# A change to a kernel

A Trainium2 kernel in raw Bass. Each change is traced through the code before it is run; then its result is given, and at the end why.

## The inputs

From the reference program:

~~~python
kernel_name = 'mk_perceiver_d1_seqx_r8_8704a6'
~~~

The reference program's inputs, by name, type and shape:

~~~text
x: float32 [1, 64, 256]
ctx_2048: float32 [1, 6272, 256]
L0_xattn_Wq: float32 [256, 256]
L0_xattn_Wk: float32 [256, 256]
L0_xattn_Wv: float32 [256, 256]
L0_attn_wq_codes: float32 [256, 2048]
L0_attn_wq_scales: float32 [8, 2048]
L0_attn_bq: float32 [2048]
L0_attn_wk_codes: float32 [256, 2048]
L0_attn_wk_scales: float32 [8, 2048]
L0_attn_bk: float32 [2048]
L0_attn_wv_codes: float32 [256, 2048]
L0_attn_wv_scales: float32 [8, 2048]
L0_attn_bv: float32 [2048]
L0_attn_wo_codes: float32 [2048, 256]
L0_attn_wo_scales: float32 [64, 256]
L0_attn_bo: float32 [256]
L0_ffn_gate_w: float32 [8, 256]
L0_ffn_gate_bias: float32 [8]
L0_ffn_shared_gw: float32 [704, 256]
L0_ffn_shared_dw: float32 [256, 352]
L0_ffn_up_w: float32 [8, 352, 256]
L0_ffn_down_w: float32 [8, 256, 176]
~~~

## The kernel

This version passes the check below. Parts that the changes do not touch are left out, as marked.

~~~python
from contextlib import ExitStack
import concourse.bass as bass
from concourse import mybir
F32 = mybir.dt.float32
F32R = mybir.dt.float32r
F16 = mybir.dt.float16
U32 = mybir.dt.uint32
ACT = mybir.ActivationFunctionType
ALU = mybir.AluOpType
AX_X = mybir.AxisListType.X
P = 128
N = 64
D = 256
DC = D // P
M = 6272
T = M // P
XH, XD = 32, 8
PAIRS = XH // 2
TERMS = 3
ROWS = TERMS * XD
RT = P // 2
PR = 2 * ROWS
KC = PAIRS * RT // P
VW = XD + 1
CT = 32
CG = P // CT
TRIO = 3
GROUPS = ((0, 0, TRIO), (TRIO * CG, TRIO, TRIO), (2 * TRIO * CG, 2 * TRIO, 2))
POS = XH // CG
HALF = N * XH // 2
SH, SD = 16, 128
HJ = SH // 2
HB = HJ // 2
FEAT = SH * SD
QB = 32
WS = 1024
RING = 2
NSL = DC * FEAT // WS
NB = D // QB
NQKV = 3 * NSL
UNITS = 4 * NSL
E, TOPK, H, HS = 8, 2, 176, 352
HC = H // 2
NR = E // 2 + 1
HID = NR * H
NK = -(-HID // P)
HR = HID - (NK - 1) * P
U = 8
PROJ, KV, TR, PV = 5, 4, 3, -1
FIRST, LAST = -(PROJ + 1), T - PV
HEAD = KV
LOOP0 = 1 - PV
ITERS = (T - PROJ - 1 - LOOP0) // U
LOOP1 = LOOP0 + ITERS * U
LAG = 7
LEAD, DEQ0, DEQ = 4, 0, 3
LN_EPS, RMS_EPS = 1e-5, 1e-6
class Tile:
    def __init__(self, i, c):
        self.i, self.c = i, c
    def ahead(self, k):
        return Tile(self.i, self.c + k)
    def exists(self):
        return self.i is not None or 0 <= self.c < T
    def slot(self, n):
        return self.c % n
    def count(self, per=1, plus=0):
        at = per * self.c + plus
        if self.i is None:
            return at if at > 0 else None
        return self.i * (U * per) + at
    def landed(self):
        n = (self.c // 4 + 1) * 16
        return n if self.i is None else self.i * (16 * U // 4) + n
def steps(engine, body, after):
    for c in range(FIRST, LOOP0):
        body(Tile(None, c))
        if c in after:
            after[c]()
    with engine.Fori(0, ITERS) as i:
        for j in range(U):
            body(Tile(i, LOOP0 + j))
    for c in range(LOOP1, LAST + 1):
        body(Tile(None, c))
def wait(engine, semaphore, count):
    if count is not None:
        engine.wait_ge(semaphore, count)
def perceiver(nc, x, ctx_t, xwq, xwkv, codes, scales, wo_scales, qkv_bias, bo, gate_w, gate_bias,
              up_w, down_w, eye, expert_ids, pair_heads, out):
    with ExitStack() as stack:
        def sb(name, shape, dt=F32):
            return stack.enter_context(nc.sbuf_tensor(name, shape, dt))
        def sem(name):
            return stack.enter_context(nc.semaphore(name))
        once = {}
        def ready(name):
            if name not in once:
                once[name] = sem(name)
            return once[name]
# ... lines 100 to 102 left out
        eps_rms = sb("eps_rms", [P, 1])
# ... lines 104 to 120 left out
        ctx_lo = sb("ctx_lo", [P, 2, DC, P], F32R)
        k_sq = sb("k_sq", [P, 2, D])
        k_ss = sb("k_ss", [P, 2, XH])
        k_ln = sb("k_ln", [P, 2, XH])
        k_r = sb("k_r", [P, 2, XH])
        k_n = sb("k_n", [P, 2, D])
        k12 = sb("k12", [P, 4, PAIRS, RT], F16)
        v_sb = sb("v_sb", [P, 8, XH, VW])
        kT = sb("kT", [P, 4, KC, P], F16)
        q_blk = sb("q_blk", [P, KC, 2, N], F16)
        blk_mask = sb("blk_mask", [P, 2])
        zeros = sb("zeros", [P, 512], F16)
        room = sb("room", [P, 4 * HALF])
        probs = room[:, 0:4 * HALF].rearrange("p (s h n) -> p s h n", s=2, h=2)
        hT = sb("hT", [P, DC, N])
        row_sum = sb("row_sum", [P, 1])
        spread = sb("spread", [P, P])
        bn = sb("bn", [P, 6])
        mv = sb("mv", [P, 2])
        mv_twin = sb("mv_twin", [P, 2])
        var = sb("var", [P, 4])
        root = sb("root", [P, 1])
        rs = sb("rs", [P, 1])
        q_f = sb("q_f", [N, D])
        q_sq = sb("q_sq", [N, D])
        q_ss = sb("q_ss", [N, 3, XH])
        q_n = sb("q_n", [N, D])
        q_room = sb("q_room", [N, PAIRS, RT], F16)
        o_sb = sb("o_sb", [P, POS, N])
        o_den = sb("o_den", [P, XH // DC])
        o_cat = sb("o_cat", [P, XH // DC, XD])
        x1 = sb("x1", [P, P])
        x1b = sb("x1b", [P, P])
        x2 = sb("x2", [P, P])
        qk_sb = room[:, 0:FEAT].rearrange("p (w s n) -> p w s n", w=2, s=2)
        v_tok = room[:, FEAT:FEAT + 1024]
        pT = room[:, 3072:3584].rearrange("p (i m) -> p i m", m=P)
        s_p = room[:, 3584:4096].rearrange("p (i b k) -> p i b k", b=2, k=N)
# ... lines 159 to 174 left out
        g_we = sb("g_we", [P, E // 2])
        sig, act_g = (room[:, k * HID:(k + 1) * HID].rearrange("p (r n) -> p r n", n=H) for k in range(2))
        hid = room[:, 2 * HID:3 * HID]
        heT = room[:, 3 * HID:3 * HID + NK * P].rearrange("p (i m) -> p i m", m=P)
        ps = stack.enter_context(nc.psum_tensor("ps", [P, 8, 512], F32))
        ps_scores = [ps[:, 0:2, :], ps[:, 2:4, :]]
        ps_kv = [ps[:, 4, :], ps[:, 5, :]]
        ps_o = [ps[:, 6, 0:2 * TRIO * N], ps[:, 7, 0:2 * N]]
        ps_oT = ps[:, 0, 0:XH // DC * VW].rearrange("p (r v) -> p r v", v=VW)
        ps_qk = [[ps[:, 0, :], ps[:, 2, :]], [ps[:, 1, :], ps[:, 3, :]]]
        ps_qkT = [[ps[:, 6, :], ps[:, 0, :]], [ps[:, 7, :], ps[:, 1, :]]]
        ps_v = [ps[:, 4, :], ps[:, 5, :]]
        ps_s = [ps[:, 2 + s, 0:2 * P] for s in range(2)]
        ps_pT = [ps[:, 6 + s, 0:2 * P] for s in range(2)]
        ps_oTh = [[ps[:, 2 * s + b, 0:HB * N].rearrange("p (j n) -> p j n", n=N) for b in range(2)] for s in range(2)]
        ps_turned = ps[:, 5, 0:P]
        ps_wo, ps_down, ps_gate = ps[:, 7, 0:P], ps[:, 6, 0:P], ps[:, 7, 0:E]
        ps_hT = [ps[:, bank, 0:P] for bank in (5, 7, 0, 1)]
        ctx_in = [sem(f"ctx_in{k}") for k in range(4)]
        ctx_hi_done, ctx_lo_done = sem("ctx_hi_done"), sem("ctx_lo_done")
        kv_mm, sq_done, ss_done = sem("kv_mm"), sem("sq_done"), sem("ss_done")
        ln_done, r_done, kn_done = sem("ln_done"), sem("r_done"), sem("kn_done")
        k1_done, k2_done, v_done = sem("k1_done"), sem("k2_done"), sem("v_done")
        keys_in = [sem(f"keys_in{k}") for k in range(4)]
        scores_mm, exp_done, pv_done = sem("scores_mm"), sem("exp_done"), sem("pv_done")
        codes_in = [sem(f"codes_in{k}") for k in range(RING)]
        scales_in = [sem(f"scales_in{k}") for k in range(RING)]
        ring_free = [sem(f"ring_free{k}") for k in range(RING)]
        qk_mm, v_mm, q_out, k_out, v_out = sem("qk_mm"), sem("v_mm"), sem("q_out"), sem("k_out"), sem("v_out")
        att_qT, att_kT, biased = sem("att_qT"), sem("att_kT"), sem("biased")
        att_mm, att_max, att_shifted = sem("att_mm"), sem("att_max"), sem("att_shifted")
        att_exp, att_sum, att_inv, att_p = sem("att_exp"), sem("att_sum"), sem("att_inv"), sem("att_p")
        pT_mm, pT_out, oT_mm, oT_out = sem("pT_mm"), sem("pT_out"), sem("oT_mm"), sem("oT_out")
        up_mm, sig_done, gs_done, hid_done, hT_mm, hT_out = (
            sem("up_mm"), sem("sig_done"), sem("gs_done"), sem("hid_done"), sem("hT_mm"), sem("hT_out"))
        q_parts = q_room[:, :, 0:PR].rearrange("p r (h a d) -> p r h a d", h=2, a=TERMS)
        def kv_bank(tile):
            if tile.i is None and tile.c in (2, 3):
                return ps[:, 9 - tile.c, :]
            return ps_kv[tile.slot(2)]
        def key_parts(tile):
            return k12[:, tile.slot(4), :, 0:PR].rearrange("p r (h a d) -> p r h a d", h=2, a=TERMS)
        def key_part(tile, a):
            return key_parts(tile)[:, :, :, a, :]
        block = stack.enter_context(nc.Block())
        @block.sync
        def _(sp):
            sp.dma_start(x_sb[:], x).then_inc(ready("x_in"), 16)
            sp.dma_start(wkv_f[:, 1], xwkv[:, 1]).then_inc(ready("wkv_in1"), 16)
            def load(t):
                if t >= 4:
                    sp.wait_ge(ctx_hi_done, t - 3)
                    sp.wait_ge(ctx_lo_done, t - 3)
                sp.dma_start(ctx_f[:, t % 4], ctx_t[t]).then_inc(ctx_in[t % 4], 16)
            def turn(t):
                sp.wait_ge(k2_done, t + 1)
                if t >= 4:
                    sp.wait_ge(scores_mm, 2 * t - 6)
                rows = k12[:, t % 4].rearrange("p r w -> p (r w)")
                sp.dma_start_transpose(kT[:, t % 4], rows).then_inc(keys_in[t % 4], 16)
            def load_codes(u):
                sp.dma_start(w_all[:, u], codes[:, u]).then_inc(codes_in[u % RING], 16)
            def load_scales(u):
                sp.wait_ge(ring_free[u % RING], u // RING + 1)
                if u < NQKV:
                    sp.dma_start(s_ring[:, u % RING, 0:512], scales[u].unsqueeze(1).to_broadcast(
                        [NB, P // NB, 512])).then_inc(scales_in[u % RING], 16)
                else:
                    sp.dma_start(s_ring[:, u % RING], wo_scales[u - NQKV].unsqueeze(0).to_broadcast(
                        [QB, P // QB, WS])).then_inc(scales_in[u % RING], 16)
            def load_experts():
                for r in range(NR):
                    sp.dma_start(up_sb[:, :, r], up_w[:, :, r]).then_inc(ready("up_in"), 16)
                sp.dma_start(dn_sb[:], down_w).then_inc(ready("down_in"), 16)
# ... lines 249 to 271 left out
        def _(pool):
            def norm_scale(name):
                pool.wait_ge(ready(name + "_var"), 6)
                nc.gpsimd.tensor_tensor(rs[:], var[:, 3:4], root[:], ALU.pow).then_inc(ready(name + "_scale"), 1)
            pool.memset(zeros[:], 0.0).then_inc(ready("zeros"), 1)
            pool.memset(q_room[:, :, PR:RT], 0.0).then_inc(ready("pads"), 1)
            pool.memset(k12[:, :, :, PR:RT], 0.0).then_inc(ready("pads"), 1)
            pool.memset(v_sb[:, :, :, XD], 1.0).then_inc(ready("v_ones"), 1)
            for k in range(RING):
                pool.memset(s_ring[0:1, k, 0:1], 0.0).then_inc(ring_free[k], 1)
            pool.memset(root[:], -0.5)
            pool.memset(minus[:], -1.0 / D).then_inc(ready("minus"), 1)
            pool.wait_ge(ready("eye_in"), 16)
            nc.gpsimd.tensor_tensor(twins[:], ident[:, 0:N].unsqueeze(1).to_broadcast([P, DC, N]),
                                    ident[:, N:P].unsqueeze(1).to_broadcast([P, DC, N]), ALU.add).then_inc(
                ready("twins"), 1)
            nc.gpsimd.tensor_copy(ident16[:], ident[:]).then_inc(ready("ident16"), 1)
            def dequantise(u):
                pool.wait_ge(codes_in[u % RING], (u // RING + 1) * 16)
                pool.wait_ge(scales_in[u % RING], (u // RING + 1) * 16)
                if u < NQKV:
                    w = w_all[:, u].rearrange("p (c n) -> p c n", c=DC)
                    s = s_ring[:, u % RING, 0:512].unsqueeze(1).to_broadcast([P, DC, 512])
                else:
                    w, s = w_all[:, u], s_ring[:, u % RING]
                nc.gpsimd.tensor_tensor(w, w, s, ALU.mult).then_inc(ring_free[u % RING], 1)
            def second_part(keys):
                wait(pool, k1_done, keys.count(plus=1))
                nc.gpsimd.tensor_tensor(
                    key_part(keys, 2),
                    k_n[:, keys.slot(2)].rearrange("p (r h d) -> p r h d", h=2, d=XD),
                    key_part(keys, 0), ALU.subtract).then_inc(k2_done, 1)
            for c in range(FIRST, LAST + 1):
                t = Tile(None, c)
                split, keys = t.ahead(PROJ + 1), t.ahead(TR)
                if keys.exists() and c < 0:
                    second_part(keys)
                if split.exists():
                    wait(pool, ctx_hi_done, split.count(plus=1))
                    nc.gpsimd.tensor_tensor(ctx_lo[:, split.slot(2)], ctx_f[:, split.slot(4)],
                                            ctx_hi[:, split.slot(2)].bitcast(F32),
                                            ALU.subtract).then_inc(ctx_lo_done, 1)
                if keys.exists() and c >= 0:
                    second_part(keys)
                u, piece = divmod(c - DEQ0, DEQ)
                if 0 <= u < UNITS and piece == 0:
                    dequantise(u)
                if split.c == 0:
                    norm_scale("ln1")
            norm_scale("ln2")
            norm_scale("ln3")
        def twin_statistics(act, name):
            act.wait_ge(ready(name + "_stats"), 2)
            nc.scalar.activation(mv_twin[N:P], mv[0:N], ACT.Copy).then_inc(ready(name + "_var"), 1)
        @block.scalar
        def _(act):
# ... lines 328 to 331 left out
            def rounded_weights(c):
                act.wait_ge(ready(f"wkv_in{c}"), 16)
                nc.scalar.activation(wkv_hi[:, c], wkv_f[:, c], ACT.Copy).then_inc(ready(f"wkv_hi{c}"), 1)
            def rounded_context(t):
                act.wait_ge(ctx_in[t], 16)
                nc.scalar.activation(ctx_hi[:, t], ctx_f[:, t], ACT.Copy).then_inc(ctx_hi_done, 1)
# ... lines 338 to 343 left out
            def queries_copied():
                act.wait_ge(ready("q_mm"), 1)
                act.wait_ge(ready("ln1_scale"), 1)
                nc.scalar.activation(q_f[:], ps[0:N, 0, 0:D], ACT.Copy, scale=rs[0:N]).then_inc(
                    ready("q_copied"), 1)
                act.wait_ge(ready("q_copied"), 1)
                nc.scalar.activation(q_sq[:], q_f[:], ACT.Square).then_inc(ready("q_sq"), 1)
            def queries_rms():
                act.wait_ge(ready("q_ss"), 1)
                nc.scalar.activation(q_ss[:, 1], q_ss[:, 0], ACT.Ln, bias=eps_rms[0:N],
                                     scale=1.0 / XD).then_inc(ready("q_ln"), 1)
                act.wait_ge(ready("q_ln"), 1)
                nc.scalar.activation(q_ss[:, 2], q_ss[:, 1], ACT.Exp, scale=-0.5).then_inc(ready("q_r"), 1)
            def exps(t, half):
                wait(act, scores_mm, t.count(2, half + 1))
                wait(act, pv_done, t.count(2, half - 3))
                nc.scalar.activation(probs[:, t.slot(2), half], ps_scores[half].rearrange("p b n -> p (b n)"),
                                     ACT.Exp).then_inc(exp_done, 1)
            def step(t):
                if t.exists():
                    exps(t, 0)
                r = t.ahead(KV)
                if r.exists():
                    a = r.slot(2)
                    wait(act, kv_mm, r.count(plus=1))
                    wait(act, ss_done, r.count(plus=-1))
                    nc.scalar.activation(k_sq[:, a], kv_bank(r)[:, 0:D], ACT.Square).then_inc(sq_done, 1)
                if r.i is None and r.c == 1:
                    queries_rms()
                if r.i is None and 0 <= r.c < HEAD:
                    nc.scalar.activation(v_sb[:, r.slot(8), :, 0:XD], kv_bank(r)[:, D:2 * D].rearrange(
                        "p (h d) -> p h d", d=XD), ACT.Copy).then_inc(v_done, 1)
                if t.exists():
                    exps(t, 1)
                if r.exists():
                    wait(act, ss_done, r.count(plus=1))
                    nc.scalar.activation(k_ln[:, a], k_ss[:, a], ACT.Ln, bias=eps_rms[:],
                                         scale=1.0 / XD).then_inc(ln_done, 1)
                    wait(act, ln_done, r.count(plus=1))
                    wait(act, kn_done, r.count(plus=-1))
                    nc.scalar.activation(k_r[:, a], k_ln[:, a], ACT.Exp, scale=-0.5).then_inc(r_done, 1)
            steps(act, step, {-4: queries_copied})
            act.wait_ge(pv_done, 2 * T)
            nc.scalar.activation(o_sb[:, 2 * TRIO:POS].rearrange("p a n -> p (a n)"), ps_o[1], ACT.Copy).then_inc(
                ready("o_pairs"), 1)
            twin_statistics(act, "ln2")
            act.wait_ge(ready("ln2_scale"), 1)
            for s in range(2):
                act.wait_ge(qk_mm, 2 * s + 1)
                nc.scalar.activation(qk_sb[:, 0, s], ps_qk[0][s], ACT.Copy, scale=rs[:]).then_inc(q_out, 1)
                act.wait_ge(qk_mm, 2 * s + 2)
                nc.scalar.activation(qk_sb[:, 1, s], ps_qk[1][s], ACT.Copy, scale=rs[:]).then_inc(k_out, 1)
            for s in range(2):
                pairs = slice(2 * s, 2 * s + 2)
                act.wait_ge(att_shifted, s + 1)
                nc.scalar.activation(s_p[:, pairs], s_p[:, pairs], ACT.Exp, scale=float(SD) ** -0.5).then_inc(att_exp, 1)
                act.wait_ge(v_mm, s + 1)
                nc.scalar.activation(v_tok[:, s * 512:(s + 1) * 512], ps_v[s], ACT.Copy, scale=rs[:]).then_inc(
                    v_out, 1)
                act.wait_ge(pT_mm, s + 1)
                nc.scalar.activation(pT[:, pairs], ps_pT[s].rearrange("p (i m) -> p i m", m=P),
                                     ACT.Copy).then_inc(pT_out, 1)
            nc.scalar.preload_act_table(ACT.Sigmoid)
            twin_statistics(act, "ln3")
            act.wait_ge(ready("gate_mm"), 1)
            act.wait_ge(ready("ln3_scale"), 1)
            nc.scalar.activation(g_sc[:], ps_gate, ACT.Sigmoid, scale=rs[:]).then_inc(ready("gate_scores"), 1)
            def hidden_out(i):
                act.wait_ge(hT_mm, i + 1)
                rows = P if i < NK - 1 else HR
                nc.scalar.activation(heT[0:rows, i], ps_hT[i % 4][0:rows], ACT.Copy).then_inc(hT_out, 1)
            for r in range(NR):
                act.wait_ge(up_mm, r + 1)
                nc.scalar.activation(sig[:, r], ps[:, r, 0:H], ACT.Sigmoid, scale=rs[:]).then_inc(sig_done, 1)
            for i in range(NK):
                hidden_out(i)
        def layernorm_dve(dve, name, src):
# ... lines 421 to 424 left out
            nc.vector.tensor_scalar(spread[:], twins[:].rearrange("p c n -> p (c n)"), row_sum[:], None,
                                    ALU.mult).then_inc(ready(name + "_spread"), 1)
            st = ready(name + "_stats")
            nc.vector.bn_stats(bn[:], src).then_inc(st, 1)
# ... lines 429 to 432 left out
        def variance_dve(dve, name):
# ... lines 434 to 436 left out
            dve.wait_ge(v, 2)
            nc.vector.tensor_scalar(var[:, 0:1], mv[:, 0:1], mv_twin[:, 0:1], 0.5, ALU.subtract, ALU.mult).then_inc(v, 1)
            nc.vector.tensor_scalar(var[:, 1:2], mv[:, 1:2], mv_twin[:, 1:2], 0.5, ALU.add, ALU.mult).then_inc(v, 1)
            dve.wait_ge(v, 4)
            nc.vector.scalar_tensor_tensor(var[:, 2:3], var[:, 0:1], var[:, 0:1], var[:, 1:2], ALU.mult,
                                           ALU.add).then_inc(v, 1)
            dve.wait_ge(v, 5)
            nc.vector.tensor_scalar(var[:, 3:4], var[:, 2:3], LN_EPS, None, ALU.add).then_inc(v, 1)
        @block.vector
        def _(dve):
            nc.vector.memset(eps_rms[:], RMS_EPS).then_inc(ready("eps_set"), 1)
            dve.wait_ge(ready("x_in"), 16)
            layernorm_dve(dve, "ln1", x_sb[:])
# ... lines 450 to 456 left out
            qp = q_n[:].rearrange("p (r h d) -> p r h d", h=2, d=XD)
            def queries_squared():
                dve.wait_ge(ready("q_sq"), 1)
                nc.vector.tensor_reduce(q_ss[:, 0], q_sq[:].rearrange("p (h d) -> p h d", d=XD), AX_X,
                                        ALU.add).then_inc(ready("q_ss"), 1)
            def queries_split():
                dve.wait_ge(ready("q_r"), 1)
                nc.vector.scalar_tensor_tensor(
                    qn, q_f[:].rearrange("p (h d) -> p h d", d=XD), float(XD) ** -0.5,
                    q_ss[:, 2].unsqueeze(2).to_broadcast([N, XH, XD]), ALU.mult, ALU.mult).then_inc(
                    ready("q_n"), 1)
                dve.wait_ge(ready("q_n"), 1)
                for a in (0, 2):
                    nc.vector.tensor_copy(q_parts[:, :, :, a, :], qp).then_inc(ready("q_parts"), 1)
                dve.wait_ge(ready("q_parts"), 2)
                nc.vector.tensor_tensor(q_parts[:, :, :, 1, :], qp, q_parts[:, :, :, 0, :],
                                        ALU.subtract).then_inc(ready("q_parts"), 1)
            def queries_placed():
                dve.wait_ge(ready("qT_mm"), 1)
                dve.wait_ge(ready("mask_in"), 16)
                q_t = ps[:, 1, :].bitcast(F16)[:, 0:KC * N].rearrange("p (c n) -> p c n", c=KC)
                for s in range(2):
                    nc.vector.tensor_scalar(q_blk[:, :, s], q_t, blk_mask[:, s:s + 1], None,
                                            ALU.mult).then_inc(ready("q_blk"), 1)
            def split_context(t):
                split = t.ahead(PROJ + 1)
                if split.i is None and split.c < 2:
                    return
                if split.exists():
                    a = split.slot(4)
                    n = (split.c // 4 + 1) * 16
                    dve.wait_ge(ctx_in[a], n if split.i is None else split.i * (16 * U // 4) + n)
                    if split.i is None and split.c == 2:
                        dve.wait_ge(ctx_hi_done, 2)
                    wait(dve, kv_mm, split.count(plus=-1))
                    nc.vector.tensor_copy(ctx_hi[:, split.slot(2)], ctx_f[:, a]).then_inc(ctx_hi_done, 1)
            def keys_summed(r):
                wait(dve, sq_done, r.count(plus=1))
                wait(dve, ln_done, r.count(plus=-1))
                nc.vector.tensor_reduce(k_ss[:, r.slot(2)], k_sq[:, r.slot(2)].rearrange(
                    "p (h d) -> p h d", d=XD), AX_X, ALU.add).then_inc(ss_done, 1)
            def values_copied(r):
                wait(dve, kv_mm, r.count(plus=1))
                wait(dve, pv_done, r.count(2, -10))
                if r.i is None and r.c == HEAD:
                    dve.wait_ge(v_done, HEAD)
                nc.vector.tensor_copy(
                    v_sb[:, r.slot(8), :, 0:XD],
                    kv_bank(r)[:, D:2 * D].rearrange("p (h d) -> p h d", d=XD)).then_inc(v_done, 1)
            def keys_scaled(r):
                kn = k_n[:, r.slot(2)].rearrange("p (h d) -> p h d", d=XD)
                wait(dve, r_done, r.count(plus=1))
                wait(dve, k2_done, r.count(plus=-1))
                nc.vector.tensor_tensor(
                    kn, kv_bank(r)[:, 0:D].rearrange("p (h d) -> p h d", d=XD),
                    k_r[:, r.slot(2)].unsqueeze(2).to_broadcast([P, XH, XD]), ALU.mult).then_inc(kn_done, 1)
                wait(dve, kn_done, r.count(plus=1))
                back = r.ahead(-4)
                if back.exists():
                    dve.wait_ge(keys_in[back.slot(4)], back.landed())
                pairs = k_n[:, r.slot(2)].rearrange("p (r h d) -> p r h d", h=2, d=XD)
                nc.vector.tensor_copy(key_parts(r)[:, :, :, 0:2, :], pairs.unsqueeze(3).to_broadcast(
                    [P, PAIRS, 2, 2, XD])).then_inc(k1_done, 1)
            def step(t):
                r = t.ahead(KV)
                if r.i is None and r.c < HEAD:
                    if r.exists():
                        keys_summed(r)
                    split_context(t)
                    if r.c == 1:
                        queries_split()
                    if r.exists():
                        keys_scaled(r)
                else:
                    split_context(t)
                    if r.exists():
                        keys_summed(r)
                        values_copied(r)
                        keys_scaled(r)
            steps(dve, step, {-4: queries_squared, -3: queries_placed})
            dve.wait_ge(pv_done, 2 * T - 1)
            nc.vector.tensor_copy(o_sb[:, 0:2 * TRIO].rearrange("p a n -> p (a n)"), ps_o[0]).then_inc(
                ready("o_trios"), 1)
            dve.wait_ge(ready("oT_cross"), 1)
            nc.vector.reciprocal(o_den[:], ps_oT[:, :, XD]).then_inc(ready("o_den"), 1)
            dve.wait_ge(ready("o_den"), 1)
            nc.vector.tensor_tensor(o_cat[:], ps_oT[:, :, 0:XD],
                                    o_den[:].unsqueeze(2).to_broadcast([P, XH // DC, XD]), ALU.mult).then_inc(
                ready("o_cat"), 1)
            dve.wait_ge(ready("o_cat"), 1)
            nc.vector.scalar_tensor_tensor(x1[:], x_sb[:], 1.0, o_cat[:].rearrange("p h d -> p (h d)"), ALU.mult, ALU.add,
                                           accum_out=row_sum[:]).then_inc(ready("x1"), 1)
            dve.wait_ge(ready("x1"), 1)
# ... lines 550 to 553 left out
            def turned(w, s, turned_mm):
                dve.wait_ge(turned_mm, s + 1)
                heads = slice(s * HB, (s + 1) * HB)
                nc.vector.tensor_tensor(
                    qkT[:, w, heads], ps_qkT[w][s].rearrange("p (j b n) -> p j b n", j=HB, b=2),
                    bias_t[:, w].rearrange("p (b j) -> p j b", b=2)[:, heads].unsqueeze(3).to_broadcast([SD, HB, 2, N]),
                    ALU.add).then_inc(biased, 1)
            def shifted(s):
                sc = ps_s[s].rearrange("p (i b k) -> p i b k", i=2, b=2)
                pairs = slice(2 * s, 2 * s + 2)
                dve.wait_ge(att_mm, s + 1)
                nc.vector.tensor_reduce(s_max[:, pairs], sc, AX_X, ALU.max).then_inc(att_max, 1)
                dve.wait_ge(att_max, s + 1)
                nc.vector.tensor_tensor(s_p[:, pairs], sc, s_max[:, pairs].unsqueeze(3).to_broadcast([P, 2, 2, N]),
                                        ALU.subtract).then_inc(att_shifted, 1)
            def normalised(s):
                pairs = slice(2 * s, 2 * s + 2)
                dve.wait_ge(att_exp, s + 1)
                nc.vector.tensor_reduce(s_sum[:, pairs], s_p[:, pairs], AX_X, ALU.add).then_inc(att_sum, 1)
                dve.wait_ge(att_sum, s + 1)
                nc.vector.reciprocal(s_inv[:, pairs], s_sum[:, pairs]).then_inc(att_inv, 1)
                dve.wait_ge(att_inv, s + 1)
                nc.vector.tensor_tensor(s_p[:, pairs], s_p[:, pairs], s_inv[:, pairs].unsqueeze(3).to_broadcast(
                    [P, 2, 2, N]), ALU.mult).then_inc(att_p, 1)
            def values_out(s):
                heads = slice(s * HB, (s + 1) * HB)
                dve.wait_ge(oT_mm, s + 1)
                for b in range(2):
                    nc.vector.tensor_tensor(
                        oT[:, b, heads], ps_oTh[s][b],
                        bias_t[:, 2, b * HJ + s * HB:b * HJ + (s + 1) * HB].unsqueeze(2).to_broadcast([SD, HB, N]),
                        ALU.add).then_inc(oT_out, 1)
# ... lines 586 to 596 left out
            dve.wait_ge(ready("x1b"), 1)
            nc.vector.scalar_tensor_tensor(x2[:], ps_wo, 1.0, x1b[:], ALU.mult, ALU.add, accum_out=row_sum[:]).then_inc(
                ready("x2"), 1)
            dve.wait_ge(ready("x2"), 1)
# ... lines 601 to 604 left out
            def link(i):
                route[0] += 1
                i.then_inc(r, 1)
                dve.wait_ge(r, route[0])
# ... lines 609 to 618 left out
            for a in range(2):
                nc.vector.tensor_scalar(g_we[a * N:(a + 1) * N], g_w[a * N:(a + 1) * N, a * E // 2:(a + 1) * E // 2],
                                        g_sum[a * N:(a + 1) * N, 1:2], rs[a * N:(a + 1) * N], ALU.mult,
                                        ALU.mult).then_inc(ready("weights"), 1)
            for r in range(NR):
                gate, up = ps[:, r, 0:H], ps[:, r, H:2 * H]
                scale = rs[:] if r == 0 else g_we[:, r - 1:r]
                dve.wait_ge(sig_done, r + 1)
                nc.vector.scalar_tensor_tensor(act_g[:, r], gate, rs[:], sig[:, r], ALU.mult,
                                               ALU.mult).then_inc(gs_done, 1)
                dve.wait_ge(gs_done, r + 1)
                if r == 1:
                    dve.wait_ge(ready("weights"), 2)
                nc.vector.scalar_tensor_tensor(hid[:, r * H:(r + 1) * H], up, scale, act_g[:, r], ALU.mult,
                                               ALU.mult).then_inc(hid_done, 1)
            dve.wait_ge(ready("down_mm"), 1)
            nc.vector.tensor_tensor(x1[:], ps_down, x2[:], ALU.add).then_inc(ready("y"), 1)
        @block.tensor
        def _(pe):
            def turn_centred(name, src, given):
                pe.wait_ge(given, 1)
                nc.tensor.matmul(ps_turned, src, ident[:], start=True, stop=False)
                pe.wait_ge(ready(name + "_spread"), 1)
                pe.wait_ge(ready("minus"), 1)
                nc.tensor.matmul(ps_turned, minus[:], spread[:], start=False, stop=True).then_inc(
                    ready(name + "_hT_mm"), 1)
            def keep_busy(n):
                for _ in range(n):
                    nc.tensor.matmul(ps[:, 3, :], zeros[:, 0:P], zeros[:], start=True, stop=True, skip_group_check=True)
            def contract(dst, rhs, **flags):
                for c in range(DC):
                    last = nc.tensor.matmul(dst, hT[:, c, :], rhs(c), start=(c == 0), stop=(c == DC - 1))
                return last
# ... lines 652 to 657 left out
            def queries_mm():
                pe.wait_ge(ready("wq_in"), 16)
                pe.wait_ge(ready("ln1_hT"), 1)
                contract(ps[0:N, 0, 0:D], lambda c: wq_sb[:, c, :]).then_inc(ready("q_mm"), 1)
            def queries_turned():
                pe.wait_ge(ready("q_parts"), 3)
                pe.wait_ge(ready("ident16"), 1)
                pe.wait_ge(ready("pads"), 2)
                flat = q_room[:].rearrange("p r w -> p (r w)")
                for c in range(KC):
                    last = nc.tensor.transpose(ps[:, 1, :].bitcast(F16)[:, c * N:(c + 1) * N],
                                               flat[:, c * P:(c + 1) * P], ident16[0:N, 0:N])
                last.then_inc(ready("qT_mm"), 1)
            def scores(t, half):
                if half == 0:
                    if t.i is None and t.c == 0:
                        pe.wait_ge(ready("q_blk"), 2)
                        pe.wait_ge(ready("v_ones"), 1)
                    pe.wait_ge(keys_in[t.slot(4)], t.landed())
                wait(pe, exp_done, t.count(2, half - 1))
                for k in range(PAIRS // 2):
                    r = half * PAIRS // 2 + k
                    e, at = k % 2, k // 2 * P
                    rows = slice(e * RT, e * RT + PR)
                    last = nc.tensor.matmul(ps_scores[half][:, e, at:at + P], kT[rows, t.slot(4), r // 2],
                                            q_blk[rows, r // 2].rearrange("p h n -> p (h n)"), start=(k < 2),
                                            stop=(k >= PAIRS // 2 - 2), skip_group_check=True)
                last.then_inc(scores_mm, 1)
            def values(t, group):
                if group == 0 and t.i is None and t.c == 0:
                    pe.wait_ge(v_done, HEAD)
                    pe.wait_ge(kn_done, HEAD)
                    for sums in ps_o:
                        nc.tensor.matmul(sums, zeros[:, 0:P], zeros[:, 0:sums.shape[1]], start=True, stop=True,
                                         skip_group_check=True)
                first, at, heads = GROUPS[group]
                if group < 2:
                    wait(pe, exp_done, t.count(2, group + 1))
                if group == 0:
                    wait(pe, v_done, t.count(plus=1))
                at = at % (2 * TRIO) * N
                moving = probs[:, t.slot(2)].rearrange("p h n -> p (h n)")
                for j in range(CG):
                    slot = first + heads * j
                    last = nc.tensor.matmul(ps_o[group // 2][CT * j:CT * j + heads * VW, at:at + heads * N],
                                            v_sb[:, t.slot(8), slot:slot + heads].rearrange("p h v -> p (h v)"),
                                            moving[:, slot * N:(slot + heads) * N], start=False, stop=False,
                                            skip_group_check=True)
                if group > 0:
                    last.then_inc(pv_done, 1)
            def project_context(kv):
                wait(pe, ctx_hi_done, kv.count(plus=1))
                if kv.i is not None or kv.c >= 6:
                    wait(pe, v_done, kv.count(plus=-1))
                    wait(pe, kn_done, kv.count(plus=-1))
                elif kv.c >= 4:
                    pe.wait_ge(v_done, kv.c - 3)
                    pe.wait_ge(kn_done, kv.c - 3)
                a, dst = kv.slot(2), kv_bank(kv)
                for c in range(DC):
                    if kv.i is None and kv.c == 0:
                        pe.wait_ge(ready(f"wkv_hi{c}"), 1)
                    nc.tensor.matmul(dst, ctx_hi[:, a, c], wkv_hi[:, c], start=(c == 0), stop=False)
                    if kv.i is None and kv.c == 0:
                        pe.wait_ge(ready(f"wkv_lo{c}"), 1)
                    nc.tensor.matmul(dst, ctx_hi[:, a, c], wkv_lo[:, c], start=False, stop=False)
                wait(pe, ctx_lo_done, kv.count(plus=1))
                for c in range(DC):
                    last = nc.tensor.matmul(dst, ctx_lo[:, a, c], wkv_hi[:, c], start=False, stop=(c == DC - 1))
                last.then_inc(kv_mm, 1)
            def step(t):
                pv, kv = t.ahead(PV), t.ahead(PROJ)
                for half in range(2):
                    if t.exists():
                        scores(t, half)
                for group in range(len(GROUPS)):
                    if pv.exists():
                        values(pv, group)
                if t.i is None and t.c == 0:
                    project_context(kv.ahead(-1))
                if kv.exists() and not (t.i is None and t.c == -1):
                    project_context(kv)
            steps(pe, step, {-5: queries_mm, -2: queries_turned})
            pe.wait_ge(ready("o_trios"), 1)
            pick = ident[:].rearrange("p (j v) -> p j v", v=CT)
            for at in range(POS):
                if at == 2 * TRIO:
                    pe.wait_ge(ready("o_pairs"), 1)
                own = at % TRIO * VW
                c, k = divmod(at, CG)
                last = nc.tensor.matmul(ps_oT[c * N:(c + 1) * N, k * CG:(k + 1) * CG], o_sb[:, at],
                                        pick[:, :, own:own + VW], start=True, stop=True, skip_group_check=True)
# ... lines 750 to 755 left out
            def project(dst, w, s):
                for c in range(DC):
                    for b in range(2):
                        last = nc.tensor.matmul(dst[b * N:(b + 1) * N], hT[:, c, :],
                                                w_all[:, 3 * (2 * b + s) + w, c * 512:(c + 1) * 512],
                                                start=(c == 0), stop=(c == DC - 1), skip_group_check=True)
                return last
            def turn_heads(w, s, copied, done):
                pe.wait_ge(copied, s + 1)
                for j in range(HB):
                    last = nc.tensor.transpose(ps_qkT[w][s][:, j * P:(j + 1) * P],
                                               qk_sb[:, w, s, j * SD:(j + 1) * SD], ident[:])
                last.then_inc(done, 1)
            def attend(s):
                pe.wait_ge(biased, 2 * s + 2)
                for j in range(s * HB, (s + 1) * HB):
                    a, i = j % 2, j // 2 % 2
                    for b in range(2):
                        at = (2 * i + b) * N
                        last = nc.tensor.matmul(ps_s[s][a * N:(a + 1) * N, at:at + N], qkT[:, 0, j, b],
                                                qkT[:, 1, j, b], start=True, stop=True, skip_group_check=True)
                last.then_inc(att_mm, 1)
            def turn_probs(s):
                pe.wait_ge(att_p, s + 1)
                for i in range(2):
                    last = nc.tensor.transpose(ps_pT[s][:, i * P:(i + 1) * P],
                                               s_p[:, 2 * s + i].rearrange("p b k -> p (b k)"), ident[:])
                last.then_inc(pT_mm, 1)
            def weigh(s):
                pe.wait_ge(v_out, s + 1)
                pe.wait_ge(pT_out, s + 1)
                for j in range(s * HB, (s + 1) * HB):
                    a, i = j % 2, j // 2
                    for b in range(2):
                        last = nc.tensor.matmul(ps_oTh[s][b][:, j % HB], v_tok[b * N:(b + 1) * N, j * SD:(j + 1) * SD],
                                                pT[b * N:(b + 1) * N, i, a * N:(a + 1) * N], start=True, stop=True,
                                                skip_group_check=True)
                last.then_inc(oT_mm, 1)
            wo = w_all[:, NQKV:].rearrange("p s (h n) -> p (s h) n", n=D)
            def join_heads(s):
                pe.wait_ge(oT_out, 2 * s + 2)
                for j in range(s * HB, (s + 1) * HB):
                    for b in range(2):
                        for c in range(DC):
                            last = nc.tensor.matmul(ps_wo[c * N:(c + 1) * N], oT[:, b, j],
                                                    wo[:, b * HJ + j, c * P:(c + 1) * P], start=(j == 0 and b == 0),
                                                    stop=(j == HJ - 1 and b == 1), skip_group_check=True)
                return last
# ... lines 804 to 833 left out
            def go_up(r):
                for c in range(DC):
                    for a in range(2):
                        last = nc.tensor.matmul(ps[a * N:(a + 1) * N, r, 0:2 * H], hT[:, c, :], up_sb[:, c, r, a],
                                                start=(c == 0), stop=(c == DC - 1), skip_group_check=True)
                last.then_inc(up_mm, 1)
            def turn_hidden(i):
                cols = hid[:, i * P:min(HID, (i + 1) * P)]
                pe.wait_ge(hid_done, (min(HID, (i + 1) * P) - 1) // H + 1)
                if i >= 4:
                    pe.wait_ge(hT_out, i - 3)
                nc.tensor.transpose(ps_hT[i % 4][0:cols.shape[1]], cols, ident[:]).then_inc(hT_mm, 1)
            def go_down(i):
                rows = P if i < NK - 1 else HR
                pe.wait_ge(hT_out, i + 1)
                for a in range(2):
                    for c in range(DC):
                        last = nc.tensor.matmul(ps_down[c * N:(c + 1) * N], heT[0:rows, i, a * N:(a + 1) * N],
                                                dn_sb[0:rows, i, a, c * P:(c + 1) * P], start=(i == 0 and a == 0),
                                                stop=(i == NK - 1 and a == 1), skip_group_check=True)
                return last
# ... lines 855 to 870 left out
def kernel(x, ctx_2048, L0_xattn_Wq, L0_xattn_Wk, L0_xattn_Wv, L0_attn_wq_codes, L0_attn_wq_scales,
# ... lines 872 to 878 left out
    def rows(w):
        w = np.asarray(w)
        return w.reshape(NB, DC, P // NB, w.shape[1]).transpose(0, 2, 1, 3).reshape(P, DC, w.shape[1])
    def halves(a):
        a = np.asarray(a)
        return a.reshape(-1, NB, DC, P // NB).transpose(0, 2, 1, 3).reshape(a.shape)
# ... lines 885 to 887 left out
    pairs = [half * PAIRS // 2 + k % 2 * (PAIRS // 4) + k // 2 for half in range(2) for k in range(PAIRS // 2)]
# ... lines 889 to 893 left out
    def v_cols(w):
        w = np.asarray(w)
        return w.reshape(-1, SH, P // QB, QB).transpose(0, 1, 3, 2).reshape(w.shape)
# ... lines 897 to 913 left out
    arrays = {
# ... lines 915 to 930 left out
        "expert_ids": np.tile(np.arange(E, dtype=np.float32), (P, 1)),
# ... lines 932 to 935 left out
    args = [nc.dram_tensor(n, a.shape, mybir.dt.from_np(a.dtype), kind="ExternalInput").ap()
            for n, a in arrays.items()]
    out = nc.dram_tensor("out", (P, P), F32, kind="ExternalOutput").ap()
# ... lines 939 to 943 left out
~~~

## The check

Each version is built for the chip and then run in the instruction-level simulator with its race detector on. The run must end, and the outputs must be finite and agree with the reference within bounds. A version can fail by a data race, a semaphore race, a deadlock, NaN or inf, wrong values, a read of memory that it has not written, or a refusal by the build. The simulator fills memory that was never written with NaN and refuses most reads of bytes that still belong to an earlier tile.

## Change 1, to the kernel above

~~~diff
--- before.py
+++ after.py
@@ -46,15 +46,18 @@
 NK = -(-HID // P)
 HR = HID - (NK - 1) * P
 U = 8
-PROJ, KV, TR, PV = 5, 4, 3, -1
-FIRST, LAST = -(PROJ + 1), T - PV
-HEAD = KV
-LOOP0 = 1 - PV
-ITERS = (T - PROJ - 1 - LOOP0) // U
+PROJ, KV, TR, PV = 5, 5, 4, -1
+FIRST, LAST = -(PROJ + 2), T - PV
+HEAD = 4
+LOOP0 = 4
+PAIR0, PAIR1 = 3, T - PROJ - 2
+ITERS = (T - PROJ - 2 - LOOP0) // U
 LOOP1 = LOOP0 + ITERS * U
 LAG = 7
 LEAD, DEQ0, DEQ = 4, 0, 3
 LN_EPS, RMS_EPS = 1e-5, 1e-6
+def singly(t):
+    return t.i is None and (t.c < PAIR0 or t.c > PAIR1)
 class Tile:
     def __init__(self, i, c):
         self.i, self.c = i, c
@@ -64,6 +67,10 @@
         return self.i is not None or 0 <= self.c < T
     def slot(self, n):
         return self.c % n
+    def odd(self):
+        return self.c % 2 == 1
+    def probs_slot(self):
+        return 0 if self.odd() else 1 + self.c // 2 % 2
     def count(self, per=1, plus=0):
         at = per * self.c + plus
         if self.i is None:
@@ -130,8 +137,8 @@
         q_blk = sb("q_blk", [P, KC, 2, N], F16)
         blk_mask = sb("blk_mask", [P, 2])
         zeros = sb("zeros", [P, 512], F16)
-        room = sb("room", [P, 4 * HALF])
-        probs = room[:, 0:4 * HALF].rearrange("p (s h n) -> p s h n", s=2, h=2)
+        room = sb("room", [P, 6 * HALF])
+        probs = room[:].rearrange("p (s h n) -> p s h n", s=3, h=2)
         hT = sb("hT", [P, DC, N])
         row_sum = sb("row_sum", [P, 1])
         spread = sb("spread", [P, P])
@@ -194,7 +201,7 @@
         ctx_hi_done, ctx_lo_done = sem("ctx_hi_done"), sem("ctx_lo_done")
         kv_mm, sq_done, ss_done = sem("kv_mm"), sem("sq_done"), sem("ss_done")
         ln_done, r_done, kn_done = sem("ln_done"), sem("r_done"), sem("kn_done")
-        k1_done, k2_done, v_done = sem("k1_done"), sem("k2_done"), sem("v_done")
+        k2_done, v_done = sem("k2_done"), sem("v_done")
         keys_in = [sem(f"keys_in{k}") for k in range(4)]
         scores_mm, exp_done, pv_done = sem("scores_mm"), sem("exp_done"), sem("pv_done")
         codes_in = [sem(f"codes_in{k}") for k in range(RING)]
@@ -296,24 +303,24 @@
                     w, s = w_all[:, u], s_ring[:, u % RING]
                 nc.gpsimd.tensor_tensor(w, w, s, ALU.mult).then_inc(ring_free[u % RING], 1)
             def second_part(keys):
-                wait(pool, k1_done, keys.count(plus=1))
+                wait(pool, kn_done, keys.count(plus=1))
                 nc.gpsimd.tensor_tensor(
                     key_part(keys, 2),
                     k_n[:, keys.slot(2)].rearrange("p (r h d) -> p r h d", h=2, d=XD),
                     key_part(keys, 0), ALU.subtract).then_inc(k2_done, 1)
             for c in range(FIRST, LAST + 1):
                 t = Tile(None, c)
-                split, keys = t.ahead(PROJ + 1), t.ahead(TR)
-                if keys.exists() and c < 0:
+                split, keys = t.ahead(PROJ + 2), t.ahead(TR)
+                if keys.exists() and c < -1:
                     second_part(keys)
                 if split.exists():
                     wait(pool, ctx_hi_done, split.count(plus=1))
                     nc.gpsimd.tensor_tensor(ctx_lo[:, split.slot(2)], ctx_f[:, split.slot(4)],
                                             ctx_hi[:, split.slot(2)].bitcast(F32),
                                             ALU.subtract).then_inc(ctx_lo_done, 1)
-                if keys.exists() and c >= 0:
+                if keys.exists() and c >= -1:
                     second_part(keys)
-                u, piece = divmod(c - DEQ0, DEQ)
+                u, piece = divmod(c + 1 - DEQ0, DEQ)
                 if 0 <= u < UNITS and piece == 0:
                     dequantise(u)
                 if split.c == 0:
@@ -356,32 +363,52 @@
                 nc.scalar.activation(q_ss[:, 2], q_ss[:, 1], ACT.Exp, scale=-0.5).then_inc(ready("q_r"), 1)
             def exps(t, half):
                 wait(act, scores_mm, t.count(2, half + 1))
-                wait(act, pv_done, t.count(2, half - 3))
-                nc.scalar.activation(probs[:, t.slot(2), half], ps_scores[half].rearrange("p b n -> p (b n)"),
+                wait(act, pv_done, t.count(2, half - 3 if t.odd() else half - 7))
+                nc.scalar.activation(probs[:, t.probs_slot(), half], ps_scores[half].rearrange("p b n -> p (b n)"),
                                      ACT.Exp).then_inc(exp_done, 1)
-            def step(t):
-                if t.exists():
-                    exps(t, 0)
-                r = t.ahead(KV)
-                if r.exists():
-                    a = r.slot(2)
-                    wait(act, kv_mm, r.count(plus=1))
-                    wait(act, ss_done, r.count(plus=-1))
-                    nc.scalar.activation(k_sq[:, a], kv_bank(r)[:, 0:D], ACT.Square).then_inc(sq_done, 1)
+            def keys_squared(r):
+                wait(act, kv_mm, r.count(plus=1))
+                wait(act, ss_done, r.count(plus=-1))
+                nc.scalar.activation(k_sq[:, r.slot(2)], kv_bank(r)[:, 0:D], ACT.Square).then_inc(sq_done, 1)
                 if r.i is None and r.c == 1:
                     queries_rms()
-                if r.i is None and 0 <= r.c < HEAD:
+                if r.i is None and r.c < HEAD:
                     nc.scalar.activation(v_sb[:, r.slot(8), :, 0:XD], kv_bank(r)[:, D:2 * D].rearrange(
                         "p (h d) -> p h d", d=XD), ACT.Copy).then_inc(v_done, 1)
-                if t.exists():
+            def keys_rms(r):
+                a = r.slot(2)
+                wait(act, ss_done, r.count(plus=1))
+                nc.scalar.activation(k_ln[:, a], k_ss[:, a], ACT.Ln, bias=eps_rms[:],
+                                     scale=1.0 / XD).then_inc(ln_done, 1)
+                wait(act, ln_done, r.count(plus=1))
+                wait(act, kn_done, r.count(plus=-1))
+                nc.scalar.activation(k_r[:, a], k_ln[:, a], ACT.Exp, scale=-0.5).then_inc(r_done, 1)
+            def step(t):
+                r = t.ahead(KV)
+                if singly(t):
+                    r = t.ahead(KV - 1 if t.c < PAIR0 else KV)
+                    if t.exists():
+                        exps(t, 0)
+                    if r.exists():
+                        keys_squared(r)
+                    if t.exists():
+                        exps(t, 1)
+                    if r.exists():
+                        keys_rms(r)
+                    return
+                if not t.odd():
+                    keys_squared(r)
+                if t.i is None and t.c == PAIR0:
+                    exps(t, 0)
+                    keys_squared(r.ahead(-1))
                     exps(t, 1)
-                if r.exists():
-                    wait(act, ss_done, r.count(plus=1))
-                    nc.scalar.activation(k_ln[:, a], k_ss[:, a], ACT.Ln, bias=eps_rms[:],
-                                         scale=1.0 / XD).then_inc(ln_done, 1)
-                    wait(act, ln_done, r.count(plus=1))
-                    wait(act, kn_done, r.count(plus=-1))
-                    nc.scalar.activation(k_r[:, a], k_ln[:, a], ACT.Exp, scale=-0.5).then_inc(r_done, 1)
+                    keys_rms(r.ahead(-1))
+                else:
+                    exps(t, 0)
+                    exps(t, 1)
+                if t.odd():
+                    keys_squared(r)
+                keys_rms(r)
             steps(act, step, {-4: queries_copied})
             act.wait_ge(pv_done, 2 * T)
             nc.scalar.activation(o_sb[:, 2 * TRIO:POS].rearrange("p a n -> p (a n)"), ps_o[1], ACT.Copy).then_inc(
@@ -479,7 +506,7 @@
                     nc.vector.tensor_scalar(q_blk[:, :, s], q_t, blk_mask[:, s:s + 1], None,
                                             ALU.mult).then_inc(ready("q_blk"), 1)
             def split_context(t):
-                split = t.ahead(PROJ + 1)
+                split = t.ahead(PROJ + 2)
                 if split.i is None and split.c < 2:
                     return
                 if split.exists():
@@ -497,7 +524,7 @@
                     "p (h d) -> p h d", d=XD), AX_X, ALU.add).then_inc(ss_done, 1)
             def values_copied(r):
                 wait(dve, kv_mm, r.count(plus=1))
-                wait(dve, pv_done, r.count(2, -10))
+                wait(dve, pv_done, r.count(2, -14))
                 if r.i is None and r.c == HEAD:
                     dve.wait_ge(v_done, HEAD)
                 nc.vector.tensor_copy(
@@ -509,14 +536,15 @@
                 wait(dve, k2_done, r.count(plus=-1))
                 nc.vector.tensor_tensor(
                     kn, kv_bank(r)[:, 0:D].rearrange("p (h d) -> p h d", d=XD),
-                    k_r[:, r.slot(2)].unsqueeze(2).to_broadcast([P, XH, XD]), ALU.mult).then_inc(kn_done, 1)
-                wait(dve, kn_done, r.count(plus=1))
+                    k_r[:, r.slot(2)].unsqueeze(2).to_broadcast([P, XH, XD]), ALU.mult)
                 back = r.ahead(-4)
                 if back.exists():
                     dve.wait_ge(keys_in[back.slot(4)], back.landed())
-                pairs = k_n[:, r.slot(2)].rearrange("p (r h d) -> p r h d", h=2, d=XD)
-                nc.vector.tensor_copy(key_parts(r)[:, :, :, 0:2, :], pairs.unsqueeze(3).to_broadcast(
-                    [P, PAIRS, 2, 2, XD])).then_inc(k1_done, 1)
+                nc.vector.tensor_tensor(
+                    key_parts(r)[:, :, :, 0:2, :],
+                    kv_bank(r)[:, 0:D].rearrange("p (r h d) -> p r h d", h=2, d=XD).unsqueeze(3).to_broadcast([P, PAIRS, 2, 2, XD]),
+                    k_r[:, r.slot(2)].rearrange("p (r h) -> p r h", h=2).unsqueeze(3).unsqueeze(4).to_broadcast([P, PAIRS, 2, 2, XD]),
+                    ALU.mult).then_inc(kn_done, 1)
             def step(t):
                 r = t.ahead(KV)
                 if r.i is None and r.c < HEAD:
@@ -527,13 +555,12 @@
                         queries_split()
                     if r.exists():
                         keys_scaled(r)
-                else:
+                elif r.exists():
+                    keys_summed(r)
                     split_context(t)
-                    if r.exists():
-                        keys_summed(r)
-                        values_copied(r)
-                        keys_scaled(r)
-            steps(dve, step, {-4: queries_squared, -3: queries_placed})
+                    values_copied(r)
+                    keys_scaled(r)
+            steps(dve, step, {-5: queries_squared, -4: queries_placed})
             dve.wait_ge(pv_done, 2 * T - 1)
             nc.vector.tensor_copy(o_sb[:, 0:2 * TRIO].rearrange("p a n -> p (a n)"), ps_o[0]).then_inc(
                 ready("o_trios"), 1)
@@ -696,7 +723,7 @@
                 if group == 0:
                     wait(pe, v_done, t.count(plus=1))
                 at = at % (2 * TRIO) * N
-                moving = probs[:, t.slot(2)].rearrange("p h n -> p (h n)")
+                moving = probs[:, t.probs_slot()].rearrange("p h n -> p (h n)")
                 for j in range(CG):
                     slot = first + heads * j
                     last = nc.tensor.matmul(ps_o[group // 2][CT * j:CT * j + heads * VW, at:at + heads * N],
@@ -726,17 +753,25 @@
                     last = nc.tensor.matmul(dst, ctx_lo[:, a, c], wkv_hi[:, c], start=False, stop=(c == DC - 1))
                 last.then_inc(kv_mm, 1)
             def step(t):
-                pv, kv = t.ahead(PV), t.ahead(PROJ)
+                kv, pv = t.ahead(PROJ), t.ahead(PV)
                 for half in range(2):
                     if t.exists():
                         scores(t, half)
-                for group in range(len(GROUPS)):
-                    if pv.exists():
-                        values(pv, group)
-                if t.i is None and t.c == 0:
-                    project_context(kv.ahead(-1))
-                if kv.exists() and not (t.i is None and t.c == -1):
+                if singly(t):
+                    for group in range(len(GROUPS)):
+                        if pv.exists():
+                            values(pv, group)
+                    if t.c == 0:
+                        project_context(kv.ahead(-1))
+                    if kv.exists() and t.c != -1:
+                        project_context(kv)
+                elif t.odd():
                     project_context(kv)
+                    project_context(kv.ahead(1))
+                else:
+                    for k in (pv.ahead(-1), pv):
+                        for group in range(len(GROUPS)):
+                            values(k, group)
             steps(pe, step, {-5: queries_mm, -2: queries_turned})
             pe.wait_ge(ready("o_trios"), 1)
             pick = ident[:].rearrange("p (j v) -> p j v", v=CT)
~~~

### Trace

1. The diff, hunk by hunk.
- Constants: KV 5, TR 4, FIRST -7, HEAD 4, LOOP0 4, PAIR0 3, PAIR1 42. With T = 49, ITERS = 38 // 8 = 4, LOOP1 = 36, LAST = 50. `singly` is added.
- `odd`, `probs_slot`; `room` grows to 6*HALF and `probs` has three slots.
- `k1_done` is removed; Pool waits on `kn_done`. Pool's offsets shift by one.
- ACT: `exps` has new pv counts and slots; `keys_squared` and `keys_rms` are split out, with a paired step.
- DVE: split offset, v_sb reuse count, `keys_scaled` recomputes from PSUM, the branch is reordered, and the after-hooks move.
- PE: values and projections are paired.

2. Pool order. Before, split = c+6 and keys = c+3; now they are c+7 and c+4, with the threshold at -1 and dequantise at c+1. Both give keys = split-3, and unit u falls before keys 3u+4 either way. Pool's sequence is unchanged, and c = -7 handles split 0. Closed.

3. Does PE cover every tile? Steps -5..-2 project 0..3, step -1 skips 4, step 0 projects 4 and 5, steps 1 and 2 project 6 and 7. Step 3 projects 8 and 9, step 5 projects 10 and 11, step 41 projects 46 and 47, step 43 projects 48. Values: steps 1 and 2 do 0 and 1, step 4 does 2 and 3, step 42 does 40 and 41, step 43 does 42, step 49 does 48. Each tile occurs once.

4. ACT coverage. For t < 3, r = t+4, so steps -4..2 give keys 0..6. Step 3 does `keys_squared(r.ahead(-1))` for 7 and then 8. Step 4 does 9, step 42 does 47, step 43 does 48. Exps 0..48 each run once. `v_sb` copies cover r = 0..3, giving `v_done` 4 before DVE waits on HEAD at r = 4.

5. DVE coverage. r = t+5 and split = t+7, so split = r+2 as before. Step -5 takes r = 0 and split 2; step 41 has split 48; step 43 has r = 48. The branch `elif r.exists()` loses no split, since split 48 belongs to r = 46. The hooks at -5 and -4 follow r = 0 and r = 1, as before.

6. Probs reuse. Odd tiles use slot 0; tiles 0, 2, 4, 6 use slots 1, 2, 1, 2. An odd t overwrites t-2: half 0 needs group 1 of that tile, 2(t-2)+1 = 2t-3, and half 1 needs 2t-2. `half - 3` gives both. An even t overwrites t-4: 2(t-4)+1+half = 2t+half-7, which matches. Half 0 holds positions 0..15, read by groups 0 and 1; group 1's increment covers both, because matmuls complete in program order. Tile 4 waits for 1 and 2. The loop adds 8 tiles per trip, which keeps parity and c//2%2. Closed.

7. v_sb reuse. Slot r%8 was last used by r-8; both its increments make 2(r-7) = 2r-14, which is the new count. r = 8 waits for 2. Closed.

8. Deadlock around the pair start? PE step 3: scores(3), then project 8 waits for `kn_done` 7, tile 6, whose ACT work is in step 2. Project 9 waits for 8, tile 7: ACT does `keys_rms(7)` in step 3 after exps(3), which needs only scores(3). ctx_hi 9 comes at DVE r = 7 after `kv_mm` 8. Next, ACT step 4 starts with keys_squared(9), needing `kv_mm` 10 from PE step 3. No cycle.

9. Middle trip, t = 20 and 21. ACT 20: keys_squared(25) waits on project 25, made by PE step 19; exps(20) waits on scores(20) and on pv of 16, done in PE step 18. PE 20 then runs values 18 and 19, whose exps were in ACT 18 and 19. ACT 21: exps need pv of 19, done in PE 20. Project 26 and 27 in PE 21 need keys 24 and 25; ACT finishes 25 in step 20. DVE r = 26 needs pv count 38, tile 18, done in PE 20. No cycle.

10. Tail. PE 43 projects 48, needing keys 46; DVE r = 48 waits for pv 82, tile 40, done in PE 42. exps(44) needs tile 40. It closes. The load/turn loop of SP is left out; the printed `load` and `turn` waits involve counts that lag these steps.

11. Removed wait in `keys_scaled`. Does the second operation read `k_n`? No: it multiplies `kv_bank(r)` by `k_r`, so the same-engine read-after-write is gone. Pool reads `k_n`, written by the first operation, which has no increment; `kn_done` sits on the second. The Trainium skill says VectorE is strict FIFO, that an engine-attached update fires on completion, and that the next op starts only once the pipe is empty. Its warning about DRAIN concerns a same-engine read without a semaphore, not this wait on a later completion. Closed in favour of order.

12. Other users of `kn_done`. PE overwrites the bank and ACT overwrites `k_r` only after it, hence after both reads. k_n slot reuse still waits for `k2_done` r-1. The first `k12` write still follows `keys_in` of r-4. For tiles 2 and 3 in banks 7 and 6, `values` waits for `kn_done` HEAD. ACT's reads of the bank precede `r_done`, and `values_copied` follows `sq_done`. No bank conflict.

13. Operands of the new `tensor_tensor`. One input is PSUM, the other SBUF, and the output is F16 in SBUF: legal placement. The shape is [P, 16, 2, 2, 8], four free dims, while the Trainium skill names a three-tensor layout with 3-D patterns. Output steps 64, 24, 8, 1: the last two merge to a run of 16, leaving three. kv steps 16, 8, 0, 1: the first two merge to 32 by 8, leaving three. k_r steps 2, 1, 0, 0: the first two merge, leaving three. Each pattern fits three dims if the builder merges them independently; no printed line shows that. This remains a risk of refusal. Values: fp16 of the same fp32 product, so part 0 and the remainder agree.

14. Space. `room` grows by 2*1024*4 = 8192 bytes per partition. Several buffer declarations are left out, so the total cannot be formed. Views of `room` for the later stages end at 4096 floats; ACT's reuse follows `pv_done` 2T, and the DVE writes follow the later attention chain.

15. ctx buffers. Split s waits for `kv_mm` s-1, covering s-2 in the same slot; Pool's ctx_lo follows ctx_hi. `keys_summed` ahead of the split only needs project r, whose inputs were split two tiles earlier. Closed.

16. Weighing. The counts, slots and orders close. The riskiest new access is Pool's read of `k_n` behind the increment on the second DVE multiply, closed by `ALU.mult).then_inc(kn_done, 1)` with the FIFO order. What remains open is the build: the four-dim operands, which merge to three, and the added 8 KiB. The forecast is a pass.

Verdict before the run: it passes the check (chance of passing: 76 in 100).

### Result

The version passed the check. It also gave the right result on a Trainium2 chip.

## Why change 1 passed

A near version failed with a data race:

~~~text
PsumBankConflict: PSUM bank conflict (core 0): Activation READ(ps) and the earlier DVE READ(ps) both use PSUM bank 5, partitions 0-31, and nothing orders them: the earlier instruction is DVE instruction #253 and engine Activation is only synchronized with DVE instructions through #252.
Prior Instruction I-1571 : DVE TensorCopy wait:S[pv_done]>=80 out=[dt.float32@v_sb_set+2016:[[2304, 128], [9, 32], [1, 8]]] in=[dt.float32@ps_set+2816:[[4096, 128], [1, 256]]]  update:S[v_done]++1
[cut]
~~~

From that version to this one:

~~~diff
--- before.py
+++ after.py
@@ -387,5 +387,5 @@
                 r = t.ahead(KV)
                 if singly(t):
-                    r = t.ahead(KV - 1)
+                    r = t.ahead(KV - 1 if t.c < PAIR0 else KV)
                     if t.exists():
                         exps(t, 0)
~~~

The paired ACT step runs one tile further ahead than the old one, so the place most easily broken is the change of offset at the two ends. Below `PAIR0` = 3, ACT uses r = t+4, giving tiles 0 to 6. Step 3 handles 7 and 8, and the pairs go on to step 42 with r = 47. Step 43 is single again and must take 48. `r = t.ahead(KV - 1 if t.c < PAIR0 else KV)` gives exactly that.

The near version had `KV - 1` in the tail too, so step 43 took tile 47 a second time. The message names DVE's TensorCopy with `pv_done` >= 80. In `values_copied`, 2r-14 = 80 gives r = 47, and tile 47 lies in bank 5. ACT's last order against DVE was `ss_done` 48 in `keys_rms(47)`, likely #252; the copy is #253. The repeated Square, likely the ACT read, then reads bank 5 beside that copy.

The rule, from the message and the PSUM page, is that two engines' accesses to one bank and quadrant need an order, two reads included. In the passing code, for every tile whose values DVE copies (from `HEAD` on), ACT's only read of the bank is the Square that increments `sq_done`; DVE's `keys_summed` waits on that before the copy. Tile 48 is in bank 4, which PE refills only after `v_done` and `kn_done` reach 47.

The trace in hindsight. The forecast was right. Step 4 decided it: "step 43 does 48" is the count that the near version breaks, and step 12 gives the order through `sq_done`.

Step 8 is false in "exps(3) needs only scores(3)": its halves also wait for `pv_done` 3 and 4, tile 1's values, made in PE step 2. The conclusion stands.

Step 11 is false in "the next op starts only once the pipe is empty": the VectorE page adds that a next op that is not held starts earlier.

Step 15 is too narrow in "only needs project r": `keys_summed` also waits for ACT's Square through `sq_done` and for `ln_done` of the tile two before. Its conclusion stands.

Step 13's risk that the build refuses the operands and step 14's unformed space sum are settled by the passing build. Steps 10 and 14 leaned partly on left-out lines.

To carry over. When a loop is re-paired with a different look-ahead, list the tile that each engine handles at the last paired step and the first single step; a repeated tile reads its PSUM bank outside the semaphore order made for the first visit.
